# A change to a kernel

A Trainium2 kernel in Tile. Each change is traced through the code before it is run; then its result is given, and at the end why.

## The inputs

From the reference program:

~~~python
kernel_name = 'mk_gps_d1_gnn_r8_cf39e1'
~~~

The reference program's inputs, by name, type and shape:

~~~text
x: float32 [12500, 256]
src: int32 [200000]
dst: int32 [200000]
edge_weight: float32 [200000]
L0_gnn_W: float32 [256, 256]
L0_gnn_b: float32 [256]
L0_mix_Wqkv: float32 [1536, 256]
L0_mix_Wout: float32 [256, 512]
L0_mix_bout: float32 [256]
L0_ffn_gate_w: float32 [256, 8]
L0_ffn_gate_b: float32 [8]
L0_ffn_w1: float32 [8, 256, 1024]
L0_ffn_b1: float32 [8, 1024]
L0_ffn_w2: float32 [8, 1024, 256]
L0_ffn_b2: float32 [8, 256]
~~~

## The kernel

This version passes the check below. Parts that the changes do not touch are left out, as marked.

~~~python
from contextlib import ExitStack
import concourse.bass as bass
import concourse.tile as tile
from concourse import mybir
from concourse.bass import ds
from concourse._compat import with_exitstack
F32 = mybir.dt.float32
F32R = mybir.dt.float32r
BF = mybir.dt.bfloat16
I32 = mybir.dt.int32
AF = mybir.ActivationFunctionType
OP = mybir.AluOpType
AX = mybir.AxisListType
PSUM = bass.MemoryType.PSUM
DRAM = bass.MemoryType.DRAM
Off = bass.IndirectOffsetOnAxis
N, D, NE = 12500, 256, 200000
# ... lines 18 to 24 stand in the diff
R = 128
NT = -(-N // R)
RL = N - (NT - 1) * R
NS = -(-NB // 4) * 4
EB = 125
EC = NE // EB
# ... lines 31 to 41 stand in the diff
JR = 256
NOJOB = E * ES
RBR = NOJOB + JR
NJ = (N + 8 * (JR - 1)) // JR + 1
# ... lines 46 to 50 left out
def gps_layer(ctx: ExitStack, tc: tile.TileContext, x, src, dst, ew, gW, gb, Wqkv, Wout, bout,
              gate_w, gate_b, w1, b1, w2, b2, out):
    nc = tc.nc
    V, S, G, T, SY = nc.vector, nc.scalar, nc.gpsimd, nc.tensor, nc.sync
# ... lines 55 to 66 stand in the diff
    dif = cst.tile([128, 128], I32, name="dif")
    G.iota(dif, pattern=[[1, 128]], base=0, channel_multiplier=-1)
    ident = cst.tile([128, 128], F32, name="ident")
    V.tensor_scalar(ident, dif, 0.0, None, op0=OP.is_equal)
    identb = cst.tile([128, 128], BF, name="identb")
    V.tensor_copy(identb, ident)
    lows = cst.tile([128, 128], BF, name="lows")
    V.tensor_scalar(lows, dif, 0.0, None, op0=OP.is_gt)
    V.scalar_tensor_tensor(lows, identb, HOT, lows, op0=OP.mult, op1=OP.add)
    lowi = cst.tile([128, 128], BF, name="lowi")
    V.tensor_scalar(lowi, dif, 0.0, None, op0=OP.is_ge)
# ... lines 78 to 80 left out
    G.iota(iof, pattern=[[1, 128]], base=0, channel_multiplier=0, allow_small_or_imprecise_dtypes=True)
# ... lines 82 to 84 left out
    G.iota(ut_i, pattern=[[-1, CT], [1, CT + 1]], base=0, channel_multiplier=0)
    U = cst.tile([128, CT, CT + 1], BF, name="U")
    V.tensor_scalar(U, ut_i, 0.0, None, op0=OP.is_gt)
# ... lines 88 to 94 left out
    first = cst.tile([2, 1], F32, name="first")
# ... lines 96 to 105 left out
    def split(hi, lo, v):
        S.activation(hi, v, AF.Copy)
        V.tensor_tensor(lo, v, hi, op=OP.subtract)
    HL = ((0, 0), (0, 1), (1, 0))
    def mul3(p, lhs, rhs, first=True, last=True):
        for i, (h, k) in enumerate(HL):
            for c in range(2):
# ... lines 113 to 173 stand in the diff
    sbh = ep.tile([EB, EC], BF, name="sbh")
    wv = ep.tile([EB, EC], F32, name="wv")
    SY.dma_start(wv, ew.rearrange("(p c) -> p c", p=EB))
    with tc.tile_pool(name="ep0", bufs=1) as ep0:
        si = ep0.tile([EB, EC], I32, name="si")
# ... lines 179 to 184 left out
        V.tensor_scalar(sb, sf, 1.0 / B, -(B - 1) / (2 * B), op0=OP.mult, op1=OP.add)
        V.tensor_scalar(sb, sb, MAGIC, None, op0=OP.add)
        V.tensor_scalar(sb, sb, MAGIC, None, op0=OP.subtract)
        V.tensor_copy(sbh, sb)
# ... lines 189 to 203 stand in the diff
    O, Of, cc, oi, cb, Rm = {}, {}, {}, {}, {}, {}
    def wide(a, n):
        return a.rearrange("p (g t) -> p g t", t=4)[:, :, None, :].to_broadcast([EB, 4, n, 4])
    def sort_one(c):
        cs = slice(c * CT, (c + 1) * CT)
        O[c] = so.tile([EB, 4, NS, 4], BF, name="O", bufs=5)
# ... lines 210 to 216 stand in the diff
        cc[c] = so.tile([NS, CT], BF, name="cc")
# ... lines 218 to 233 stand in the diff
            pc = sps.tile([EB, 4, NS], F32, name="pc")
            T.matmul(pc, lows[:EB, :EB], O[c][:, g].rearrange("p s t -> p t s"), start=True, stop=False)
            for t in range(4):
                T.matmul(pc[:, t, :], cc[c][:, 4 * g + t:4 * g + t + 1].to_broadcast([NS, EB]),
                         identb[:NS, :NS], start=False, stop=(t == 3))
            S.activation(cb[c][:, g].rearrange("p s t -> p t s"), pc, AF.Relu, bias=nhot[:EB])
    def sort_rank(c):
# ... lines 241 to 246 left out
        with nc.allow_low_precision("one term of the sum is not zero"):
            V.tensor_reduce(rk.rearrange("p (g t) -> p g t", t=4), f4.rearrange("p g s t -> p g t s"),
                            axis=AX.X, op=OP.add)
        R = so.tile([EB, 4, RC, 4], BF, name="R")
# ... lines 251 to 260 left out
    def sort_place(c):
        pm = sps.tile([NS, RC, 2], F32, name="pq")
        for t in range(CT):
            T.matmul(pm, Of[c][:, t // 4, t % 4, :], Rm[c][:, t // 4, t % 4], start=(t == 0), stop=(t == CT - 1))
        ms = so.tile([NS, RC, 2], F32, name="ms", bufs=3)
# ... lines 266 to 272 stand in the diff
        for i in range(NCH + 5):
            if 0 <= i - 5 < NCH:
                sort_store(i - 5, ms.pop(i - 5))
            if i < NCH:
# ... lines 277 to 285 left out
            if i < NCH:
                pf[i] = sort_hot(i)
            if 0 <= i - 2 < NCH:
# ... lines 289 to 297 stand in the diff
                SY.dma_start(xg[g][:, :nb], x[g * R:(g + nb) * R].rearrange("(b p) d -> p b d", p=R))
                return
            V.memset(xg[g][:, nb - 1], 0.0)
# ... lines 301 to 310 stand in the diff
                V.bn_stats(st[:, b], xg[g][:, b])
            for b in range(nb):
# ... lines 313 to 368 stand in the diff
    aps = ctx.enter_context(tc.tile_pool(name="aps", bufs=1, space=PSUM))
    ml, gt, sel, acc, old = {}, {}, {}, {}, {}
    LEAD = 10
    now = dict(P=0.0, E=0.0, V=0.0, A=0.0)
    def spend(cost):
        for k, c in zip("EVA", cost):
            if c:
                now[k] = max(now[k], now["P"]) + c
    def fits(cost):
# ... lines 378 to 384 stand in the diff
                self.done = True
                return False
            if c is None:
                return False
# ... lines 389 to 442 stand in the diff
            select(k, i)
        for i in range(nt):
            q, r = divmod(i, GB * tb)
            if r == GB * tb // 2 and (q + 1) * GB < NB:
                lists(k, q + 1)
            if i + LEAD < nt:
# ... lines 449 to 474 stand in the diff
                sq[b] = at.tile([R, 16, DH], F32, name="sq")
            p = aps.tile([R, 512], F32, name="kvp", bufs=2)
            mul3(p, lambda h, c: xt[b][:, h, c, :], lambda h, c: WkvT[:, h, c, u * 512:(u + 1) * 512])
            S.activation(sq[b][:, u * 8:u * 8 + 8, :].rearrange("p a b -> p (a b)"), p, AF.Square)
            S.activation(kv[b][:, u], p, AF.Copy)
        def var(b):
            ss[b] = at.tile([R, 16], F32, name="ss")
            V.tensor_reduce(ss[b], sq.pop(b), axis=AX.X, op=OP.add)
            V.tensor_scalar(ss[b], ss[b], 1.0 / DH, EPS, op0=OP.mult, op1=OP.add)
            V.tensor_tensor(ss[b][:, :8], ss[b][:, :8], ss[b][:, 8:], op=OP.mult)
            S.activation(ss[b][:, :8], ss[b][:, :8], AF.Sqrt)
        def scale(b):
            s = ss.pop(b)
            V.reciprocal(s[:, :8], s[:, :8])
            v = kv[b][:, 1].rearrange("p (a b) -> p a b", a=8)
            V.tensor_tensor(v, v, s[:, :8, None].to_broadcast([R, 8, DH]), op=OP.mult)
        def dot(b, hh):
            for h in hh:
# ... lines 493 to 527 stand in the diff
            T.matmul(p, db[:, h, :], Wq[:, h, :], start=True, stop=True)
            S.activation(Tt[:, h, :], p, AF.Copy)
            yield (440, 0, 0)
        for c in range(2):
            p = aps.tile([128, D], F32, name="kvp", bufs=2)
            for h in range(4):
                T.matmul(p, Tt[:, h, c * 128:(c + 1) * 128], WoT[:, h, :], start=(h == 0), stop=(h == 3))
            split(Mw[:, 0, c, :], Mw[:, 1, c, :], p)
# ... lines 536 to 567 stand in the diff
    V.tensor_copy(bad, o2)
    ecst.close()
# ... lines 570 to 578 stand in the diff
                w_i = fb.tile([EB, 1], F32, name="w_i")
# ... lines 580 to 586 stand in the diff
                pe = fbp.tile([EB, EB], F32, name="pe")
                T.matmul(pe, s_f.to_broadcast([EB, EB]), ident[:EB, :EB], start=True, stop=True)
                eq = fb.tile([EB, EB], F32, name="eq")
                V.tensor_scalar(eq, pe, s_f, None, op0=OP.is_equal)
                pq = fbp.tile([EB, D], F32, name="pq")
                T.matmul(pq, eq, m, start=True, stop=True)
                low = fb.tile([EB, EB], F32, name="low")
                V.tensor_scalar(low, dif[:EB, :EB], 0.0, None, op0=OP.is_lt)
                V.tensor_tensor(low, low, eq, op=OP.mult)
                du = fb.tile([EB, 1], F32, name="du")
                V.tensor_reduce(du, low, axis=AX.X, op=OP.add)
                V.tensor_scalar(du, du, BIG, None, op0=OP.mult)
# ... lines 599 to 607 stand in the diff
    gwt = rp.tile([128, 2, E], F32, name="gwt", bufs=1)
    SY.dma_start(gwt, gate_w.rearrange("(a p) e -> p a e", p=128))
    gbt = rp.tile([128, E], F32, name="gbt", bufs=1)
    SY.dma_start(gbt, bcast(gate_b, 128, E))
# ... lines 612 to 615 left out
    base = rp.tile([128, E], F32, name="base", bufs=1)
    V.tensor_scalar(base, iof[:, :E], float(ES), -1.0, op0=OP.mult, op1=OP.add)
    tok = rp.tile([128, 1], F32, name="tok", bufs=1)
    G.iota(tok, pattern=[[1, 1]], base=1, channel_multiplier=1, allow_small_or_imprecise_dtypes=True)
    there = rp.tile([128, 1], F32, name="there", bufs=1)
    V.tensor_scalar(there, tok, float(RL), None, op0=OP.is_le)
    RG = 4
    NG = -(-NT // RG)
    A = {}
    snap = {}
    sent = [0]
    kept = [0]
    def bc(a):
        return a[:, :, None].to_broadcast([R, RG, E])
    def bce(a):
        return a[:R, None, :].to_broadcast([R, RG, E])
# ... lines 632 to 652 stand in the diff
        if j == 0:
            A["row", q] = rp.tile([R, RG, RW], F32, name="row", bufs=3)
            A["mv", q] = rp.tile([R, RG, 2], F32, name="rmv", bufs=3)
        row = A["row", q]
        V.tensor_tensor(row[:, j:j + 2, D:2 * D], A.pop(("py", i)), A.pop(("e", i)), op=OP.add)
        st = rp.tile([R, 2, 6], F32, name="rst")
        for b in range(2):
            V.bn_stats(st[:, b], row[:, j + b, D:2 * D])
        for b in range(2):
            V.bn_aggr(A["mv", q][:, j + b], st[:, b])
        if j + 2 == nr(q):
            n = nr(q)
            A["rs", q] = rp.tile([R, RG], F32, name="rrs")
            S.activation(A["rs", q][:, :n], A["mv", q][:, :n, 1], AF.Sqrt, bias=epsc[:R])
            if q == NG - 1:
                n -= 1
                SY.dma_start(out[(NT - 1) * R:], row[:RL, n, D:2 * D])
            SY.dma_start(out[q * RG * R:(q * RG + n) * R].rearrange("(b p) d -> p b d", p=R), row[:, :n, D:2 * D])
    def norm(q):
        rs, mv, row = A.pop(("rs", q)), A.pop(("mv", q)), A["row", q]
# ... lines 673 to 677 left out
    def turn(i):
        q, j = i // 2, i % 2 * 2
        p = A["pt", i] = cps.tile([128, 2, 2, R], F32, name="pl")
        for b in range(2):
            for c in range(2):
                T.transpose(p[:, b, c, :], A["row", q][:, j + b, c * 128:(c + 1) * 128], ident)
# ... lines 684 to 687 left out
        pl = A["pl", i] = cps.tile([R, 2, E], F32, name="pl")
# ... lines 689 to 702 left out
        V.tensor_reduce(mx, lg, axis=AX.X, op=OP.max)
        V.tensor_tensor(lg, lg, bc(mx), op=OP.subtract)
# ... lines 705 to 710 left out
        V.tensor_reduce(sm, lg, axis=AX.X, op=OP.add)
        V.reciprocal(sm, sm)
        V.tensor_tensor(lg, lg, bc(sm), op=OP.mult)
        V.tensor_reduce(pr, lg, axis=AX.X, op=OP.max)
        V.tensor_tensor(t3, lg, bc(pr), op=OP.is_equal)
        V.tensor_tensor(t3, t3, bce(rev), op=OP.mult)
        V.tensor_reduce(sm, t3, axis=AX.X, op=OP.max)
        oh = A["oh", q] = rp.tile([R, RG, E], F32, name="oh", bufs=3)
        V.tensor_tensor(oh, bce(rev), bc(sm), op=OP.is_equal)
# ... lines 720 to 740 left out
        V.tensor_tensor(t3, t3, oh, op=OP.mult)
        V.tensor_reduce(s, t3, axis=AX.X, op=OP.add)
        V.tensor_tensor(t3, oh, bce(lim), op=OP.mult)
        V.tensor_reduce(e_, t3, axis=AX.X, op=OP.add)
        V.tensor_tensor(e_, s, e_, op=OP.is_ge)
        si = A["si", q] = rp.tile([R, RG], I32, name="rsi", bufs=3)
        V.scalar_tensor_tensor(si, e_, BIG, s, op0=OP.mult, op1=OP.add)
# ... lines 748 to 751 left out
    def send(q, j):
        if not (0 <= q < NG and j < nr(q)):
            return
        G.indirect_dma_start(out=rb_d[:, :], out_offset=Off(ap=A["si", q][:, j:j + 1], axis=0),
                             in_=A["row", q][:, j], in_offset=None, bounds_check=NOJOB - 1, oob_is_err=False)
        now["P"] += 1045
        if j == nr(q) - 1:
            del A["si", q], A["row", q]
            sent[0] = q + 1
    def route_gen():
        npair = NT // 2
        def ready(i):
            return kept[0] * B >= min(N, 2 * (i + 1) * R) or kept[0] == NB
        for i in range(2):
            while not ready(i):
# ... lines 767 to 792 stand in the diff
                send(q - 2, 2 * j + 1)
            if 0 <= q - 1 < NG:
# ... lines 795 to 806 left out
    done = rp.tile([1, E], F32, name="done", bufs=1)
# ... lines 808 to 813 left out
    def choose(counts, n, last):
        def t(name, *sh):
            return rp.tile([1, *sh], F32, name=name)
# ... lines 817 to 819 left out
        V.tensor_tensor(av, counts, est, op=OP.subtract)
        V.tensor_scalar(av, av, float(CAP), float(JR - 1) if last else 0.0, op0=OP.min, op1=OP.add)
        V.tensor_scalar(av, av, 1.0 / JR, -(JR - 1) / (2.0 * JR), op0=OP.mult, op1=OP.add)
        V.tensor_scalar(av, av, MAGIC, None, op0=OP.add)
        V.scalar_tensor_tensor(av, av, MAGIC, done, op0=OP.subtract, op1=OP.subtract)
        V.tensor_tensor(x3, incl, av[:, None, :].to_broadcast([1, E, E]), op=OP.mult)
        V.tensor_reduce(pr, x3, axis=AX.X, op=OP.add)
        jj = iof[:1, :W]
        V.tensor_tensor(cm, pr[:, None, :].to_broadcast([1, W, E]), jj[:, :, None].to_broadcast([1, W, E]), op=OP.is_le)
        V.tensor_reduce(ej, cm, axis=AX.X, op=OP.add)
        V.tensor_tensor(w3, cm, pr[:, None, :].to_broadcast([1, W, E]), op=OP.mult)
        V.tensor_reduce(tj, w3, axis=AX.X, op=OP.max)
        V.tensor_tensor(w3, ej[:, :, None].to_broadcast([1, W, E]), iof[:1, None, :E].to_broadcast([1, W, E]), op=OP.is_equal)
        V.tensor_tensor(w3, w3, done[:, None, :].to_broadcast([1, W, E]), op=OP.mult)
        V.tensor_reduce(dj, w3, axis=AX.X, op=OP.add)
        V.tensor_tensor(dj, dj, tj, op=OP.subtract)
        V.tensor_tensor(dj, dj, jj, op=OP.add)
        job = rp.tile([1, 2, W], I32, name="job", bufs=3)
        V.tensor_scalar(tj, ej, float(ES), None, op0=OP.mult)
        V.scalar_tensor_tensor(tj, dj, float(JR), tj, op0=OP.mult, op1=OP.add)
        V.tensor_scalar(job[:, 0], tj, float(NOJOB), None, op0=OP.min)
        V.tensor_scalar(job[:, 1], ej, float(E - 1), None, op0=OP.min)
        V.tensor_tensor(pr, pr, av, op=OP.subtract)
        V.tensor_scalar(pr, pr, -1.0, float(n), op0=OP.mult, op1=OP.add)
        V.tensor_scalar(pr, pr, 0.0, None, op0=OP.max)
        V.tensor_tensor(pr, pr, av, op=OP.min)
        V.tensor_tensor(done, done, pr, op=OP.add)
# ... lines 847 to 849 left out
    fx = {}
    def job_load(n, job, k):
# ... lines 852 to 858 stand in the diff
        b2t = xp.tile([2, D], F32R, name="b2t", bufs=3)
        SY.dma_start(b2t.bitcast(F32), b2_d[ds(ev, 1)].rearrange("e h d -> (e h) d"))
        JB[n] = dict(rt=rt, ev=ev, b1=b1t, b2=b2t)
# ... lines 862 to 868 left out
    def w_part(n, k, p, lo):
        j = JB[n]
        if k == 1:
            if p == 0 and not lo:
                j["w1"] = fx["pool"].tile([128, 2, 2, F], F32R, name="w1h", bufs=1)
# ... lines 874 to 879 left out
    def half(lo, h, l, v):
        if lo:
            V.tensor_tensor(l, v, h, op=OP.subtract)
        else:
            S.activation(h, v, AF.Copy)
# ... lines 885 to 887 left out
        p = j["px"] = aps.tile([128, 2, 2, 128], F32, name="dots")
# ... lines 889 to 898 left out
        j["ph", p] = ph = aps.tile([128, 2, JR], F32, name="kvp", bufs=2)
# ... lines 900 to 911 left out
    def job_down(n, p):
        j = JB[n]
        if p == 0:
            j["py"] = aps.tile([128, 2, D], F32, name="acc")
# ... lines 916 to 927 left out
    def job_out(n, i):
        j = JB[n]
        xp = fx["pool"]
        y, rt = j["y"][:, i], j["rt"][:, i]
        if i == 0:
            j["u"] = xp.tile([128, 2, D], F32, name="u")
            j["tj"] = xp.tile([128, 2], I32, name="tj")
            ti = xp.tile([128, 2], F32, name="ti")
            V.tensor_scalar(ti, j["rt"][:, :, 2 * D + 1], 0.0, BIG, op0=OP.is_equal, op1=OP.mult)
# ... lines 937 to 945 stand in the diff
        V.tensor_tensor(u, u, rt[:, D:2 * D], op=OP.add)
    def job_put(n, i):
        j = JB[n]
        G.indirect_dma_start(out=out, out_offset=Off(ap=j["tj"][:, i:i + 1], axis=0), in_=j["u"][:, i], in_offset=None,
# ... lines 950 to 953 left out
    def job_gen():
# ... lines 955 to 972 left out
        for t in range(-12, 8 * NJ + 20):
# ... lines 974 to 1002 left out
            m, r = divmod(t - 1, 8)
            if r < 4 and is_job(m):
# ... lines 1005 to 1011 stand in the diff
                w_load(m, 2, r)
            if r >= 4 and is_job(m + 1):
                while not load(m + 1):
                    yield None
# ... lines 1016 to 1018 left out
    def work(limit):
        n = 0
        while n < limit and fits((1, 1, 1)):
            n += 1
            if not ag.done:
                if ag.step():
                    continue
                if ag.done:
                    wcst.close()
                    fx["stack"] = ctx.enter_context(ExitStack())
                    fx["pool"] = fx["stack"].enter_context(tc.tile_pool(name="xp", bufs=2, side="right"))
                continue
            p = rg.step()
            if fits((1, 1, 1)):
# ... lines 1033 to 1042 stand in the diff
        work(4)
_INS = ["x", "src", "dst", "edge_weight", "L0_gnn_W", "L0_gnn_b", "L0_mix_Wqkv", "L0_mix_Wout", "L0_mix_bout",
        "L0_ffn_gate_w", "L0_ffn_gate_b", "L0_ffn_w1", "L0_ffn_b1", "L0_ffn_w2", "L0_ffn_b2"]
# ... lines 1046 to 1060 left out
~~~

## The check

Each version is built for the chip and then run in the instruction-level simulator with its race detector on. The run must end, and the outputs must be finite and agree with the reference within bounds. A version can fail by a data race, a semaphore race, a deadlock, NaN or inf, wrong values, a read of memory that it has not written, or a refusal by the build. The simulator fills memory that was never written with NaN and refuses most reads of bytes that still belong to an earlier tile. Tile gives a tile its slot at its first write; tiles of one tag take their slots in the order in which the code first writes them, while other ready work may be reordered; a deadlock over slots is found when the kernel is built.

## Change 1, to the kernel above

~~~diff
--- before.py
+++ after.py
@@ -18,7 +18,7 @@
 H, DH = 8, 64
 E, F, CAP = 8, 1024, 1954
 EPS = 1e-5
-B = 118
+B = 115
 NB = -(-N // B)
 NL = N - (NB - 1) * B
 NP = NB * B
@@ -31,11 +31,11 @@
 CT = 16
 NCH = EC // CT
 RC = 48
-CH = (28, NCH - 28)
-TB = (5, 12)
-LCAP = tuple(t * 128 for t in TB)
-LROW = tuple(c + RC for c in LCAP)
-LRR = tuple(-(-NS * r // (64 * RC)) * 64 * RC for r in LROW)
+CH = (0, 16, 46, NCH)
+TB = (0, 2, 6, 16)
+LCAP = TB[-1] * 128
+LROW = LCAP + RC
+LRR = -(-NS * LROW // (64 * RC)) * 64 * RC
 GB = 12
 RW = 2 * D + 2
 ES = 2048
@@ -55,12 +55,12 @@
     ctx.enter_context(tc.manual_schedule())
     cst = ctx.enter_context(tc.tile_pool(name="cst", bufs=1))
     dram = ctx.enter_context(tc.tile_pool(name="dram", bufs=1, space=DRAM))
-    z_d = dram.tile([NT * R, D], F32, name="z_d")
-    e1_d = dram.tile([NP, D], F32, name="e1_d")
+    xn_d = dram.tile([NT * R, D], F32, name="xn_d")
+    h_d = dram.tile([NP, D], F32, name="h_d")
     b1_d = dram.tile([E, 128, F // 128], F32, name="b1_d")
     b2_d = dram.tile([E, 2, D], F32, name="b2_d")
     xt_d = dram.tile([NT, 128, 4 * R], F32, name="xt_d")
-    L_d = [dram.tile([LRR[k] // RC, 2 * RC], F32, name=f"L{k}_d") for k in range(2)]
+    L_d = dram.tile([LRR // RC, 2 * RC], F32, name="L_d")
     rb_d = dram.tile([RBR, RW], F32, name="rb_d")
     def bcast(ap, p, n, off=0):
         return bass.AP(tensor=ap.tensor, offset=ap.offset + off, ap=[[0, p], [1, n]])
@@ -113,61 +113,16 @@
                 T.matmul(p, lhs(h, c), rhs(k, c), start=(first and i == 0 and c == 0), stop=(last and i == 2 and c == 1))
     Mw = cst.tile([128, 2, 2, D], F32R, name="Mw")
     ga = ctx.enter_context(tc.tile_pool(name="ga", bufs=2))
-    zr = ga.tile([128, 1024], F32, name="zr", bufs=1)
+    zr = ga.tile([128, 512], F32, name="zr", bufs=1)
     G.memset(zr, 0.0)
     def zero_fill(v):
         v = v.rearrange("a b -> (a b)").rearrange("(p q) -> p q", p=128)
         per = v.shape[1]
-        for q in range(0, per, 1024):
-            n = min(per, q + 1024) - q
+        for q in range(0, per, 512):
+            n = min(per, q + 512) - q
             SY.dma_start(v[:, q:q + n], zr[:, :n])
             yield
-    wcst = ctx.enter_context(ExitStack())
-    wp = wcst.enter_context(tc.tile_pool(name="wp", bufs=1, side="right"))
-    WgT = wp.tile([128, 2, 2, D], F32R, name="WgT")
-    WkvT = wp.tile([128, 2, 2, 2 * H * DH], F32R, name="WkvT")
-    WoT = wp.tile([128, 4, D], F32, name="WoT")
-    Wq = wp.tile([128, 4, D], F32, name="Wq")
-    with tc.tile_pool(name="pw", bufs=2) as pw, tc.tile_pool(name="pwp", bufs=2, space=PSUM) as pwp:
-        wg = pw.tile([128, 2, D], F32, name="wg")
-        SY.dma_start(wg, gW.rearrange("(a p) c -> p a c", p=128))
-        SY.dma_start(Wq, Wqkv[0:512].rearrange("(a p) c -> p a c", p=128))
-        wo = pw.tile([128, 2, 512], F32, name="wo")
-        SY.dma_start(wo, Wout.rearrange("(a p) c -> p a c", p=128))
-        cent = pw.tile([128, 128], F32, name="cent")
-        V.tensor_copy(cent, ident)
-        for h in range(2):
-            hs = slice(h * 64, h * 64 + 64)
-            V.tensor_scalar(cent[hs, hs], cent[hs, hs], -1.0 / DH, None, op0=OP.add)
-        wkv = pw.tile([128, 8, D], F32, name="wkv")
-        SY.dma_start(wkv, Wqkv[512:1536].rearrange("(a p) c -> p a c", p=128))
-        for a in range(2):
-            p = pwp.tile([128, 2, 128], F32, name="p")
-            for c in range(2):
-                T.transpose(p[:, c, :], wg[:, a, c * 128:(c + 1) * 128], ident)
-            split(WgT[:, 0, :, a * 128:(a + 1) * 128], WgT[:, 1, :, a * 128:(a + 1) * 128], p)
-        for a in range(4):
-            p = pwp.tile([128, 2, 128], F32, name="p")
-            for c in range(2):
-                T.transpose(p[:, c, :], wo[:, c, a * 128:(a + 1) * 128], ident)
-            S.activation(WoT[:, a, :], p.rearrange("p a b -> p (a b)"), AF.Copy)
-        for a in range(8):
-            p = pwp.tile([128, 2, 128], F32, name="p")
-            for c in range(2):
-                T.matmul(p[:, c, :], wkv[:, a, c * 128:(c + 1) * 128], cent, start=True, stop=True)
-            split(WkvT[:, 0, :, a * 128:(a + 1) * 128], WkvT[:, 1, :, a * 128:(a + 1) * 128], p)
-        b1r = pw.tile([E * F // 128, 128], F32, name="b1r")
-        SY.dma_start(b1r, b1.rearrange("e (f p) -> (e f) p", p=128))
-        pb = pwp.tile([128, 2, 128], F32, name="p")
-        T.transpose(pb[:, 0, :64], b1r, ident[:64, :64])
-        b1t = pw.tile([128, E, F // 128], F32, name="b1t")
-        S.activation(b1t.rearrange("p a b -> p (a b)"), pb[:, 0, :64], AF.Copy)
-        SY.dma_start(b1_d.rearrange("e p f -> p e f"), b1t)
-        b2r = pw.tile([E, D], F32, name="b2r")
-        SY.dma_start(b2r, b2)
-        b2h = pw.tile([E, 2, D], F32R, name="b2h")
-        split(b2h[:, 0], b2h[:, 1], b2r)
-        SY.dma_start(b2_d, b2h.bitcast(F32))
+    WgT = cst.tile([128, 2, 2, D], F32R, name="WgT")
     ecst = ctx.enter_context(ExitStack())
     ep = ecst.enter_context(tc.tile_pool(name="ep", bufs=1))
     key = ep.tile([EB, EC], F32, name="key")
@@ -189,15 +144,22 @@
         V.scalar_tensor_tensor(sf, sb, -float(B), sf, op0=OP.mult, op1=OP.add)
         V.tensor_copy(key, di)
         V.scalar_tensor_tensor(key, key, 128.0, sf, op0=OP.mult, op1=OP.add)
-    for k in range(2):
-        for _ in zero_fill(L_d[k]):
-            pass
-    cnt = cst.tile([NS, 4], F32, name="cnt")
+    for _ in zero_fill(L_d):
+        pass
+    cnt = cst.tile([NS, 2], F32, name="cnt")
     V.memset(cnt, 0.0)
-    lbase = cst.tile([NS, 2], F32, name="lbase")
-    for k in range(2):
-        G.iota(lbase[:, k:k + 1], pattern=[[1, 1]], base=0, channel_multiplier=2 * LROW[k],
-               allow_small_or_imprecise_dtypes=True)
+    lbase = cst.tile([NS, 1], F32, name="lbase")
+    G.iota(lbase, pattern=[[1, 1]], base=0, channel_multiplier=2 * LROW, allow_small_or_imprecise_dtypes=True)
+    wcst = ctx.enter_context(ExitStack())
+    wp = wcst.enter_context(tc.tile_pool(name="wp", bufs=1, side="right"))
+    WkvT = wp.tile([128, 2, 2, 2 * H * DH], F32R, name="WkvT")
+    WoT = wp.tile([128, 4, D], F32, name="WoT")
+    Wq = wp.tile([128, 4, D], F32, name="Wq")
+    wg = wp.tile([128, 2, D], F32, name="wg")
+    wo = wp.tile([128, 2, 512], F32, name="wo")
+    wkv = wp.tile([128, 8, D], F32, name="wkv")
+    b1r = wp.tile([E * F // 128, 128], F32, name="b1r")
+    b2r = wp.tile([E, D], F32, name="b2r")
     scst = ecst.enter_context(ExitStack())
     so = scst.enter_context(tc.tile_pool(name="so", bufs=2))
     sps = scst.enter_context(tc.tile_pool(name="sps", bufs=2, space=PSUM, side="right"))
@@ -210,7 +172,6 @@
         V.tensor_tensor(O[c], io4[:EB, None, :NS].to_broadcast([EB, 4, NS, 4]), wide(sbh[:, cs], NS),
                         op=OP.is_equal)
     def sort_hot(c):
-        k = int(c >= CH[0])
         pf = sps.tile([NS, CT + 1], F32, name="pq")
         for t in range(CT):
             T.matmul(pf, O[c][:, t // 4, :, t % 4], U[:EB, t, :], start=(t == 0), stop=(t == CT - 1))
@@ -218,16 +179,14 @@
         S.activation(cc[c], pf[:, :CT], AF.Copy)
         oi[c] = so.tile([NS, 1], I32, name="oi", bufs=6)
         of = so.tile([NS, 1], F32, name="of")
-        V.tensor_scalar(of, cnt[:, 0:1], float(LCAP[k]), 2.0, op0=OP.min, op1=OP.mult)
-        V.tensor_add(oi[c], of, lbase[:, k:k + 1])
+        V.tensor_scalar(of, cnt[:, 0:1], float(LCAP), 2.0, op0=OP.min, op1=OP.mult)
+        V.tensor_add(oi[c], of, lbase)
         return pf
     def sort_sum(c, pf):
         V.tensor_add(cnt[:, 0:1], cnt[:, 0:1], pf[:, CT:CT + 1])
         V.tensor_tensor(cnt[:, 1:2], cnt[:, 1:2], pf[:, CT:CT + 1], op=OP.max)
-        if c == CH[0] - 1 or c == NCH - 1:
-            k = int(c >= CH[0])
-            V.tensor_copy(cnt[:, 2 + k:3 + k], cnt[:, 0:1])
-            V.memset(cnt[:, 0:1], 0.0)
+        if c + 1 in CH[1:-1]:
+            V.tensor_scalar(cnt[:, 0:1], cnt[:, 0:1], 128.0 * TB[CH.index(c + 1)], None, op0=OP.max)
     def sort_count(c):
         cb[c] = so.tile([EB, 4, NS, 4], BF, name="cb")
         for g in range(4):
@@ -266,7 +225,7 @@
         S.activation(ms, pm, AF.Copy)
         return ms
     def sort_store(c, ms):
-        G.indirect_dma_start(out=L_d[int(c >= CH[0])][:, :], out_offset=Off(ap=oi.pop(c)[:, :1], axis=1),
+        G.indirect_dma_start(out=L_d[:, :], out_offset=Off(ap=oi.pop(c)[:, :1], axis=1),
                              in_=ms.rearrange("p a b -> p (a b)"), in_offset=None)
     def sort_gen():
         pf, ms = {}, {}
@@ -289,9 +248,9 @@
                 sort_rank(i - 2)
             yield max(0, i - 4)
     sg = sort_gen()
-    with tc.tile_pool(name="zp", bufs=2) as zp, tc.tile_pool(name="zps", bufs=2, space=PSUM) as zps:
-        xg, mv, rs, xn, zs, pt, px = {}, {}, {}, {}, {}, {}, {}
-        def z_load(g):
+    with tc.tile_pool(name="zp", bufs=2) as zp:
+        xg, mv, rs, xn = {}, {}, {}, {}
+        def ln_load(g):
             nb = min(4, NT - g)
             xg[g] = zp.tile([R, 4, D], F32, name="xg", bufs=3)
             if g + nb < NT:
@@ -301,10 +260,8 @@
             if nb > 1:
                 SY.dma_start(xg[g][:, :nb - 1], x[g * R:(NT - 1) * R].rearrange("(b p) d -> p b d", p=R))
             SY.dma_start(xg[g][:RL, nb - 1], x[(NT - 1) * R:])
-        def z_stats(g):
+        def ln_stats(g):
             nb = min(4, NT - g)
-            if g + 8 < NT:
-                z_load(g + 8)
             st = zp.tile([R, 4, 6], F32, name="st")
             mv[g] = zp.tile([R, 4, 2], F32, name="mv")
             for b in range(nb):
@@ -313,56 +270,43 @@
                 V.bn_aggr(mv[g][:, b], st[:, b])
             rs[g] = zp.tile([R, 2, 4], F32, name="rs")
             S.activation(rs[g][:, 0, :nb], mv[g][:, :nb, 1], AF.Sqrt, bias=epsc[:R])
-        def z_norm(g):
+        def ln_norm(g):
             nb = min(4, NT - g)
             r = rs.pop(g)
             V.reciprocal(r[:, 0, :nb], r[:, 0, :nb])
             V.scalar_tensor_tensor(r[:, 1, :nb], mv.pop(g)[:, :nb, 0], -1.0, r[:, 0, :nb], op0=OP.mult, op1=OP.mult)
-            xn[g] = zp.tile([R, 4, D], F32, name="xn")
+            xn = zp.tile([R, 4, D], F32, name="xn")
             for b in range(nb):
-                S.activation(xn[g][:, b], xg[g][:, b], AF.Identity, bias=r[:, 1, b:b + 1], scale=r[:, 0, b:b + 1])
+                S.activation(xn[:, b], xg[g][:, b], AF.Identity, bias=r[:, 1, b:b + 1], scale=r[:, 0, b:b + 1])
             xg.pop(g)
-            zs[g] = zp.tile([R, 4, D], F32, name="zs")
-        def z_turn(b):
-            p = zps.tile([128, 2, R], F32, name="pt")
-            for c in range(2):
-                T.transpose(p[:, c, :], xn[b // 4 * 4][:, b % 4, c * 128:(c + 1) * 128], ident[:R, :R])
-            pt[b] = zp.tile([128, 2, 2, R], F32R, name="xt", bufs=5)
-            S.activation(pt[b][:, 0], p, AF.Copy)
-            px[b] = p
-        def z_low(b):
-            V.tensor_tensor(pt[b][:, 1], px.pop(b), pt[b][:, 0], op=OP.subtract)
-            SY.dma_start(xt_d[b], pt[b].rearrange("p h a b -> p (h a b)").bitcast(F32))
-        def z_mul(b):
-            g, j = b // 4 * 4, b % 4
-            pz = zps.tile([R, D], F32, name="pz")
-            t = pt.pop(b)
-            mul3(pz, lambda h, c: t[:, h, c, :], lambda h, c: WgT[:, h, c, :])
-            S.activation(zs[g][:, j], pz, AF.Copy)
-            if b == NT - 1 or j == 3:
-                nb = min(4, NT - g)
-                SY.dma_start(z_d[g * R:(g + nb) * R].rearrange("(b p) d -> p b d", p=R), zs[g][:, :nb])
-        def z_gen():
-            z_load(0)
-            z_load(4)
-            for i in range(NT + 9):
-                if i % 4 == 0 and i < NT:
-                    z_stats(i)
-                if i % 4 == 2 and 0 <= i - 2 < NT:
-                    z_norm(i - 2)
-                if 0 <= i - 8 < NT:
-                    z_mul(i - 8)
-                if 0 <= i - 6 < NT:
-                    z_low(i - 6)
-                if 0 <= i - 5 < NT:
-                    z_turn(i - 5)
+            SY.dma_start(xn_d[g * R:(g + nb) * R].rearrange("(b p) d -> p b d", p=R), xn[:, :nb])
+        def ln_gen():
+            ln_load(0)
+            ln_load(4)
+            for g in range(0, NT + 4, 4):
+                if g < NT:
+                    if g + 8 < NT:
+                        ln_load(g + 8)
+                    ln_stats(g)
                 yield
-        zg = z_gen()
+                if 0 <= g - 4 < NT:
+                    ln_norm(g - 4)
+                yield
+        zg = ln_gen()
+        next(zg)
+        for a, v in ((wg, gW.rearrange("(a p) c -> p a c", p=128)), (wo, Wout.rearrange("(a p) c -> p a c", p=128)),
+                     (Wq, Wqkv[0:512].rearrange("(a p) c -> p a c", p=128)),
+                     (wkv, Wqkv[512:1536].rearrange("(a p) c -> p a c", p=128)),
+                     (b1r, b1.rearrange("e (f p) -> (e f) p", p=128)), (b2r, b2)):
+            SY.dma_start(a, v)
+        sdone0 = lns = 0
         for k in sg:
-            next(zg, None)
-            next(zg, None)
-            if k == CH[0]:
+            sdone0 += 1
+            if k == CH[1]:
                 break
+            while lns < 56 * sdone0 / (2 * CH[1]):
+                lns += 1
+                next(zg, None)
         for _ in zg:
             pass
     at = wcst.enter_context(tc.tile_pool(name="at", bufs=2, side="right"))
@@ -378,7 +322,7 @@
         return all(now[k] <= now["P"] + 1500 for k, c in zip("EVA", cost) if c)
     class Stream:
         def __init__(self, gen):
-            self.gen, self.cost, self.done = gen, (0, 0, 0), False
+            self.gen, self.done = gen, False
         def step(self):
             c = next(self.gen, "end")
             if c == "end":
@@ -389,54 +333,57 @@
             spend(c)
             return True
     def lists(k, q):
-        tb = TB[k]
+        tb = TB[k + 1] - TB[k]
         ng = min(GB, NB - q * GB)
-        mt = ml[k, "mt", q] = ga.tile([128, GB, tb, 2], F32, name="mt", padded_shape=[128, GB, max(TB), 2])
-        lv = bass.AP(tensor=L_d[k].tensor, offset=L_d[k].offset + q * GB * LROW[k] * 2,
-                     ap=[[2 * tb, 128], [2 * LROW[k], ng], [1, 2 * tb]])
+        mt = ml[k, "mt", q] = ga.tile([128, GB, tb, 2], F32, name="mt", padded_shape=[128, GB, max(TB[2] - TB[1], TB[3] - TB[2]), 2])
+        lv = bass.AP(tensor=L_d.tensor, offset=L_d.offset + (q * GB * LROW + TB[k] * 128) * 2,
+                     ap=[[2 * tb, 128], [2 * LROW, ng], [1, 2 * tb]])
         SY.dma_start(mt[:, :ng].rearrange("p a b c -> p a (b c)"), lv)
-        ki = ga.tile([128, GB, tb], I32, name="ki", padded_shape=[128, GB, max(TB)])
+        ki = ga.tile([128, GB, tb], I32, name="ki", padded_shape=[128, GB, max(TB[2] - TB[1], TB[3] - TB[2])])
         V.tensor_copy(ki[:, :ng], mt[:, :ng, :, 0])
-        ds_ = ml[k, "dst", q] = ga.tile([128, GB, tb], I32, name="dsti", padded_shape=[128, GB, max(TB)])
+        ds_ = ml[k, "dst", q] = ga.tile([128, GB, tb], I32, name="dsti", padded_shape=[128, GB, max(TB[2] - TB[1], TB[3] - TB[2])])
         V.tensor_scalar(ds_[:, :ng], ki[:, :ng], 7, None, op0=OP.logical_shift_right)
         V.tensor_scalar(ki[:, :ng], ki[:, :ng], 127, None, op0=OP.bitwise_and)
-        sl = ml[k, "sl", q] = ga.tile([128, GB, tb], F32, name="sl", padded_shape=[128, GB, max(TB)])
+        sl = ml[k, "sl", q] = ga.tile([128, GB, tb], F32, name="sl", padded_shape=[128, GB, max(TB[2] - TB[1], TB[3] - TB[2])])
         V.tensor_copy(sl[:, :ng], ki[:, :ng])
     def fetch(k, i):
-        b, t = divmod(i, TB[k])
+        b, t = divmod(i, TB[k + 1] - TB[k])
         q, j = divmod(b, GB)
         gt[i] = ga.tile([128, D], F32, name="g", bufs=LEAD + 2)
-        G.indirect_dma_start(out=gt[i], out_offset=None, in_=z_d[:, :],
+        G.indirect_dma_start(out=gt[i], out_offset=None, in_=xn_d[:, :],
                              in_offset=Off(ap=ml[k, "dst", q][:, j, t:t + 1], axis=0))
         now["P"] = max(now["P"], now["E"] - 8000, now["V"] - 8000) + 1045
     def select(k, i):
-        b, t = divmod(i, TB[k])
+        b, t = divmod(i, TB[k + 1] - TB[k])
         q, j = divmod(b, GB)
         sel[i] = ga.tile([128, B], F32, name="s1", bufs=5)
         V.tensor_scalar(sel[i], iof[:, :B], ml[k, "sl", q][:, j, t:t + 1], ml[k, "mt", q][:, j, t, 1:2],
                         op0=OP.is_equal, op1=OP.mult)
         spend((0, 160, 0))
-    def load_old(k, b):
-        old[b] = ga.tile([B, D], F32, name="old", bufs=4)
+    def rows_of(v, p):
+        n = min(2, NB - 2 * p)
+        return v[2 * p * B:(2 * p + n) * B].rearrange("(b r) d -> r b d", r=B), n
+    def load_old(k, p):
+        if k and 2 * p < NB:
+            old[p] = ga.tile([B, 2, D], F32, name="old", bufs=3)
+            v, n = rows_of(h_d, p)
+            SY.dma_start(old[p][:, :n], v)
+    def keep(k, p):
+        v, n = rows_of(h_d, p)
+        e = ga.tile([B, 2, D], F32, name="new")
+        a = acc.pop(p)
         if k:
-            SY.dma_start(old[b], e1_d[b * B:(b + 1) * B])
-            return
-        nb = B
-        if b == NB - 1:
-            nb = NL
-            V.memset(old[b], 0.0)
-        SY.dma_start(old[b][:nb], x[b * B:b * B + nb])
-    def keep(b):
-        e = ga.tile([B, D], F32, name="new", bufs=3)
-        V.tensor_tensor(e, acc.pop(b), old.pop(b), op=OP.add)
-        SY.dma_start(e1_d[b * B:(b + 1) * B], e)
-        spend((0, 340, 0))
+            V.tensor_tensor(e[:, :n], a[:, :n], old.pop(p)[:, :n], op=OP.add)
+            spend((0, 600, 0))
+        else:
+            S.activation(e[:, :n], a[:, :n], AF.Copy)
+            spend((0, 0, 550))
+        SY.dma_start(v, e[:, :n])
     def gather(k, pool, nacc, beside):
-        tb = TB[k]
+        tb = TB[k + 1] - TB[k]
         nt = NB * tb
         lists(k, 0)
         load_old(k, 0)
-        load_old(k, 1)
         for i in range(LEAD):
             fetch(k, i)
         for i in range(2):
@@ -449,26 +396,67 @@
                 fetch(k, i + LEAD)
             if i + 2 < nt:
                 select(k, i + 2)
-            b, t = divmod(i, tb)
+            p, t = divmod(i, 2 * tb)
             if t == 0:
-                if b + 2 < NB:
-                    load_old(k, b + 2)
-                acc[b] = pool.tile([B, D], F32, name="acc", bufs=nacc)
-            T.matmul(acc[b], sel.pop(i), gt.pop(i), start=(t == 0), stop=(t == tb - 1))
+                load_old(k, p + 1)
+                acc[p] = pool.tile([B, 2, D], F32, name="acc", bufs=nacc)
+            T.matmul(acc[p][:, t // tb], sel.pop(i), gt.pop(i), start=(t % tb == 0), stop=(t % tb == tb - 1))
             spend((440, 0, 0))
-            if nacc == 1 and t == tb - 1:
-                keep(b)
-            if nacc > 1 and t == 1 and b:
-                keep(b - 1)
+            if nacc == 1 and (t == 2 * tb - 1 or i == nt - 1):
+                keep(k, p)
+            if nacc > 1 and t == 1 and p:
+                keep(k, p - 1)
             beside(i, nt)
         if nacc > 1:
-            keep(NB - 1)
+            keep(k, (NB - 1) // 2)
     def attn_gen():
+        cent = wp.tile([128, 128], F32, name="cent")
+        V.tensor_copy(cent, ident)
+        for h in range(2):
+            hs = slice(h * 64, h * 64 + 64)
+            V.tensor_scalar(cent[hs, hs], cent[hs, hs], -1.0 / DH, None, op0=OP.add)
+        for a in range(8):
+            p = aps.tile([128, 2, 128], F32, name="kvp", bufs=2)
+            for c in range(2):
+                T.matmul(p[:, c, :], wkv[:, a, c * 128:(c + 1) * 128], cent, start=True, stop=True)
+            split(WkvT[:, 0, :, a * 128:(a + 1) * 128], WkvT[:, 1, :, a * 128:(a + 1) * 128], p)
+            yield (440, 400, 400)
+        for a in range(2):
+            p = aps.tile([128, 2, 128], F32, name="kvp", bufs=2)
+            for c in range(2):
+                T.transpose(p[:, c, :], wg[:, a, c * 128:(c + 1) * 128], ident)
+            split(WgT[:, 0, :, a * 128:(a + 1) * 128], WgT[:, 1, :, a * 128:(a + 1) * 128], p)
+            yield (250, 400, 400)
+        for a in range(4):
+            p = aps.tile([128, 2, 128], F32, name="kvp", bufs=2)
+            for c in range(2):
+                T.transpose(p[:, c, :], wo[:, c, a * 128:(a + 1) * 128], ident)
+            S.activation(WoT[:, a, :], p.rearrange("p a b -> p (a b)"), AF.Copy)
+            yield (250, 0, 400)
+        pb = aps.tile([128, 2, 128], F32, name="kvp", bufs=2)
+        T.transpose(pb[:, 0, :64], b1r, ident[:64, :64])
+        b1t = wp.tile([128, E, F // 128], F32, name="b1t")
+        S.activation(b1t.rearrange("p a b -> p (a b)"), pb[:, 0, :64], AF.Copy)
+        SY.dma_start(b1_d.rearrange("e p f -> p e f"), b1t)
+        b2h = wp.tile([E, 2, D], F32R, name="b2h")
+        split(b2h[:, 0], b2h[:, 1], b2r)
+        SY.dma_start(b2_d, b2h.bitcast(F32))
+        yield (150, 300, 500)
         dots = aps.tile([128, 4, 128], F32, name="dots")
-        xt, sq, kv, ss = {}, {}, {}, {}
+        xa, xt, px, sq, kv, ss = {}, {}, {}, {}, {}, {}
         def load(b):
-            xt[b] = at.tile([128, 2, 2, R], F32R, name="axt", bufs=4)
-            SY.dma_start(xt[b].rearrange("p h a b -> p (h a b)").bitcast(F32), xt_d[b])
+            xa[b] = at.tile([R, D], F32, name="xa", bufs=4)
+            SY.dma_start(xa[b], xn_d[b * R:(b + 1) * R])
+        def turn(b):
+            p = px[b] = aps.tile([128, 2, R], F32, name="kvp", bufs=2)
+            a = xa.pop(b)
+            for c in range(2):
+                T.transpose(p[:, c, :], a[:, c * 128:(c + 1) * 128], ident)
+            xt[b] = at.tile([128, 2, 2, R], F32R, name="axt", bufs=3)
+            S.activation(xt[b][:, 0], p, AF.Copy)
+        def low(b):
+            V.tensor_tensor(xt[b][:, 1], px.pop(b), xt[b][:, 0], op=OP.subtract)
+            SY.dma_start(xt_d[b], xt[b].rearrange("p h a r -> p (h a r)").bitcast(F32))
         def half(b, u):
             if u == 0:
                 kv[b] = at.tile([R, 2, 512], F32, name="kv", bufs=3)
@@ -493,35 +481,40 @@
                 hs = slice(h * 128, h * 128 + 128)
                 T.matmul(dots[:, h, :], kv[b][:, 0, hs], kv[b][:, 1, hs], start=(b == 0 and h == 0),
                          stop=(b == NT - 1 and h == 3), skip_group_check=True)
+        def is_tile(b):
+            return 0 <= b < NT
         load(0)
         load(1)
-        for i in range(NT + 2):
+        for i in range(NT + 3):
             if i + 2 < NT:
                 load(i + 2)
-            if i < NT:
-                half(i, 0)
+            if is_tile(i):
+                turn(i)
+                yield (250, 0, 300)
+            if is_tile(i - 1):
+                half(i - 1, 0)
+            if is_tile(i):
+                low(i)
+            yield (1330, 340, 1050)
+            if is_tile(i - 2):
+                var(i - 2)
+            if is_tile(i - 3):
+                dot(i - 3, (0, 1))
+            yield (440, 1300, 100)
+            if is_tile(i - 1):
+                half(i - 1, 1)
             yield (1330, 0, 1050)
-            if 0 <= i - 1 < NT:
-                var(i - 1)
-            yield (0, 1300, 100)
-            if 0 <= i - 2 < NT:
-                dot(i - 2, (0, 1))
-            yield (440, 0, 0)
-            if i < NT:
-                half(i, 1)
-            yield (1330, 0, 1050)
-            if 0 <= i - 1 < NT:
-                scale(i - 1)
-            yield (0, 650, 0)
-            if 0 <= i - 2 < NT:
-                dot(i - 2, (2, 3))
-            yield (440, 0, 0)
-        db = at.tile([128, 4, 128], F32, name="db", bufs=1)
+            if is_tile(i - 2):
+                scale(i - 2)
+            if is_tile(i - 3):
+                dot(i - 3, (2, 3))
+            yield (440, 650, 0)
+        db = at.tile([128, 4, 128], F32, name="sq")
         V.memset(db, 0.0)
         for u in range(2):
             us = slice(u * 64, u * 64 + 64)
             S.activation(db[us, :, us], dots[us, :, us], AF.Copy, scale=1.0 / N)
-        Tt = at.tile([128, 4, D], F32, name="Tt", bufs=1)
+        Tt = at.tile([128, 4, D], F32, name="kv", bufs=3)
         yield (0, 0, 0)
         for h in range(4):
             p = aps.tile([128, D], F32, name="kvp", bufs=2)
@@ -536,32 +529,33 @@
             yield (1750, 300, 300)
     ag = Stream(attn_gen())
     zrg = zero_fill(rb_d)
-    left = 2 * (NCH + 5) - 2 * (CH[0] + 5)
-    sdone = [0]
-    def beside_first(i, n):
-        if i % 4 == 0:
+    left = [2 * (CH[k + 1] + 5) for k in range(3)]
+    sdone = [sdone0]
+    def beside_sort(k, i, n):
+        if i % 3 == 0:
             next(zrg, None)
-        while sdone[0] < left * (i + 1) / n:
+        w0, w1 = left[k], left[k + 1]
+        while sdone[0] < w0 + (w1 - w0) * (i + 1) / n:
             sdone[0] += 1
             next(sg, None)
             spend((1600, 1300, 3400) if sdone[0] % 2 else (3400, 3700, 200))
         while not ag.done and fits((1, 1, 1)):
             if not ag.step():
                 break
-    gather(0, aps, 1, beside_first)
+    for k in range(2):
+        gather(k, aps, 1, lambda i, n: beside_sort(k, i, n))
     for g in (sg, zrg):
         for _ in g:
             pass
-    ov = so.tile([NS, 3], F32, name="ov")
+    ov = so.tile([NS, 2], F32, name="ov")
     V.tensor_scalar(ov[:, 0:1], cnt[:, 1:2], float(RC), None, op0=OP.is_gt)
-    for k in range(2):
-        V.tensor_scalar(ov[:, k + 1:k + 2], cnt[:, 2 + k:3 + k], float(LCAP[k]), None, op0=OP.is_gt)
-    po = sps.tile([3, NS], F32, name="pq")
+    V.tensor_scalar(ov[:, 1:2], cnt[:, 0:1], float(LCAP), None, op0=OP.is_gt)
+    po = sps.tile([2, NS], F32, name="pq")
     T.matmul(po, ov, ident[:NS, :NS], start=True, stop=True)
-    o1 = so.tile([3, 1], F32, name="o1")
+    o1 = so.tile([2, 1], F32, name="o1")
     V.tensor_reduce(o1, po, axis=AX.X, op=OP.max)
-    po2 = sps.tile([1, 3], F32, name="pq")
-    T.matmul(po2, o1, ident[:3, :3], start=True, stop=True)
+    po2 = sps.tile([1, 2], F32, name="pq")
+    T.matmul(po2, o1, ident[:2, :2], start=True, stop=True)
     o2 = so.tile([1, 1], F32, name="o2")
     V.tensor_reduce(o2, po2, axis=AX.X, op=OP.max)
     bad = cst.tile([1, 1], I32, name="bad")
@@ -570,9 +564,9 @@
     badv = nc.values_load(bad[0:1, 0:1], min_val=0, max_val=1)
     with tc.If(badv > 0):
         with tc.tile_pool(name="fb", bufs=1) as fb, tc.tile_pool(name="fbp", bufs=1, space=PSUM) as fbp:
-            for _ in zero_fill(L_d[1]):
-                pass
-            SY.dma_start(e1_d[:N], x)
+            for v in (L_d, h_d):
+                for _ in zero_fill(v):
+                    pass
             with tc.For_i(0, EC) as i:
                 s_i = fb.tile([EB, 1], I32, name="s_i")
                 d_i = fb.tile([EB, 1], I32, name="d_i")
@@ -580,7 +574,7 @@
                 for t, a in ((s_i, src), (d_i, dst), (w_i, ew)):
                     SY.dma_start(t, a.rearrange("(c p) -> c p", p=EB)[ds(i, 1), :].rearrange("c p -> p c"))
                 m = fb.tile([EB, D], F32, name="m")
-                G.indirect_dma_start(out=m, out_offset=None, in_=z_d[:, :], in_offset=Off(ap=d_i[:, :1], axis=0))
+                G.indirect_dma_start(out=m, out_offset=None, in_=xn_d[:, :], in_offset=Off(ap=d_i[:, :1], axis=0))
                 V.tensor_scalar(m, m, w_i, None, op0=OP.mult)
                 s_f = fb.tile([EB, 1], F32, name="s_f")
                 V.tensor_copy(s_f, s_i)
@@ -599,9 +593,9 @@
                 w_x = fb.tile([EB, 1], I32, name="w_x")
                 V.tensor_tensor(w_x, du, s_f, op=OP.add)
                 cur = fb.tile([EB, D], F32, name="cur")
-                G.indirect_dma_start(out=cur, out_offset=None, in_=e1_d[:, :], in_offset=Off(ap=s_i[:, :1], axis=0))
+                G.indirect_dma_start(out=cur, out_offset=None, in_=h_d[:, :], in_offset=Off(ap=s_i[:, :1], axis=0))
                 V.tensor_add(cur, cur, pq)
-                G.indirect_dma_start(out=e1_d[:, :], out_offset=Off(ap=w_x[:, :1], axis=0), in_=cur, in_offset=None,
+                G.indirect_dma_start(out=h_d[:, :], out_offset=Off(ap=w_x[:, :1], axis=0), in_=cur, in_offset=None,
                                      bounds_check=N - 1, oob_is_err=False)
     rp = ctx.enter_context(tc.tile_pool(name="rp", bufs=2))
     cps = ctx.enter_context(tc.tile_pool(name="cps", bufs=1, space=PSUM))
@@ -632,21 +626,32 @@
     def nr(q):
         return min(RG, NT - q * RG)
     def load_pair(i):
-        A["xt", i] = rp.tile([128, 2, 2, 2, R], F32R, name="xt", bufs=3)
+        A["xt", i] = rp.tile([128, 2, 2, 2, R], F32R, name="xt")
         SY.dma_start(A["xt", i].rearrange("p b h a r -> p b (h a r)").bitcast(F32),
                      xt_d[2 * i:2 * i + 2].rearrange("b p f -> p b f"))
-        e = A["e", i] = rp.tile([R, 2, D], F32, name="e", bufs=3)
-        if 2 * i + 2 < NT:
-            SY.dma_start(e, e1_d[2 * i * R:(2 * i + 2) * R].rearrange("(b p) d -> p b d", p=R))
-            return
-        V.memset(e[:, 1], 0.0)
-        SY.dma_start(e[:, 0], e1_d[2 * i * R:(2 * i + 1) * R])
-        SY.dma_start(e[:RL, 1], e1_d[(2 * i + 1) * R:N])
+        for k, v in (("h", h_d), ("e", x)):
+            e = A[k, i] = rp.tile([R, 2, D], F32, name=k, bufs=2 if k == "h" else 3)
+            if 2 * i + 2 < NT:
+                SY.dma_start(e, v[2 * i * R:(2 * i + 2) * R].rearrange("(b p) d -> p b d", p=R))
+                continue
+            V.memset(e[:, 1], 0.0)
+            SY.dma_start(e[:, 0], v[2 * i * R:(2 * i + 1) * R])
+            SY.dma_start(e[:RL, 1], v[(2 * i + 1) * R:N])
+    def turn_h(i):
+        h = A.pop(("h", i))
+        p = A["ph", i] = cps.tile([128, 2, 2, R], F32, name="pl")
+        for b in range(2):
+            for c in range(2):
+                T.transpose(p[:, b, c, :], h[:, b, c * 128:(c + 1) * 128], ident)
+    def turned_h(i):
+        ht = A["ht", i] = rp.tile([128, 2, 2, 2, R], F32R, name="ht")
+        split(ht[:, 0], ht[:, 1], A.pop(("ph", i)))
     def mix(i):
         py = A["py", i] = cps.tile([R, 2, D], F32, name="py")
-        xt = A.pop(("xt", i))
+        xt, ht = A.pop(("xt", i)), A.pop(("ht", i))
         for b in range(2):
             mul3(py[:, b], lambda h, c: xt[:, b, h, c, :], lambda h, c: Mw[:, h, c, :], last=False)
+            mul3(py[:, b], lambda h, c: ht[:, h, b, c, :], lambda h, c: WgT[:, h, c, :], first=False, last=False)
             T.matmul(py[:, b], ones2[:, :R], bhl, start=False, stop=True)
     def stat(i):
         q, j = i // 2, i % 2 * 2
@@ -767,26 +772,34 @@
                 yield None
             load_pair(i)
             yield (0, 0, 0)
+        turn_h(0)
+        yield (500, 0, 0)
+        turned_h(0)
+        yield (0, 600, 600)
         for q in range(NG + 2):
             for j in range(2):
                 i, k = 2 * q + j, 2 * (q - 1) + j
                 prev = 0 <= k < npair
                 if i < npair:
+                    mix(i)
+                    yield (2800, 0, 0)
+                send(q - 2, 2 * j)
+                if i + 1 < npair:
+                    turn_h(i + 1)
+                    yield (500, 0, 0)
+                    turned_h(i + 1)
+                if i < npair:
+                    stat(i)
+                    yield (0, 2100, 600)
                     if i + 2 < npair:
                         while not ready(i + 2):
                             yield None
                         load_pair(i + 2)
-                    mix(i)
-                    yield (1560, 0, 0)
                 if prev:
                     turn(k)
-                    send(q - 2, 2 * j)
-                    yield (250, 0, 0)
+                    yield (500, 0, 0)
                     turned(k)
-                if i < npair:
-                    stat(i)
-                    yield (0, 1500, 600)
-                if prev:
+                    yield (0, 0, 600)
                     logit(k)
                     yield (120, 0, 0)
                     bias(k)
@@ -852,7 +865,7 @@
         rv = nc.sync.value_load(job[0:1, 0, k:k + 1], min_val=0, max_val=NOJOB)
         ev = nc.sync.value_load(job[0:1, 1, k:k + 1], min_val=0, max_val=E - 1)
         xp = fx["pool"]
-        rt = xp.tile([128, 2, RW], F32, name="rt", bufs=4)
+        rt = xp.tile([128, 2, RW], F32, name="rt", bufs=3)
         SY.dma_start(rt, rb_d[ds(rv, JR)].rearrange("(a p) c -> p a c", p=128))
         b1t = xp.tile([128, 8], F32, name="b1t", bufs=3)
         SY.dma_start(b1t, b1_d[ds(ev, 1)].rearrange("e p f -> p (e f)"))
@@ -937,9 +950,9 @@
             V.scalar_tensor_tensor(j["tj"], j["rt"][:, :, 2 * D + 1], -1.0, ti, op0=OP.add, op1=OP.add)
         u = j["u"][:, i]
         V.tensor_scalar(u, y, FMAX, 1.0e4, op0=OP.is_gt, op1=OP.mult)
-        v = xp.tile([128, D], F32, name="v")
+        v = xp.tile([128, D], F32, name="v", bufs=1)
         V.tensor_scalar(v, y, -FMAX, -1.0e4, op0=OP.is_lt, op1=OP.mult)
-        fin = xp.tile([128, D], I32, name="fin")
+        fin = xp.tile([128, D], I32, name="fin", bufs=1)
         V.tensor_scalar(fin, y, 0.0, 0.0, op0=OP.mult, op1=OP.is_equal)
         V.tensor_tensor(u, u, v, op=OP.add)
         V.copy_predicated(u, fin, y)
@@ -1005,7 +1018,7 @@
                 h_part(m, r, False)
             if s == 0 and is_job(n - 1):
                 y_part(n - 1)
-            if s >= 5:
+            if s == 7:
                 load(n + 2)
             m, r = divmod(t + 4, 8)
             if r < 4 and is_job(m):
@@ -1033,10 +1046,9 @@
                 p = jg.step() or p
             return
     def beside_second(i, n):
-        tb = TB[1]
-        kept[0] = max(0, (i - 1) // tb)
+        kept[0] = i // (2 * (TB[3] - TB[2])) * 2
         work(4)
-    gather(1, cps, 2, beside_second)
+    gather(2, cps, 2, beside_second)
     kept[0] = NB
     while not (rg.done and jg.done):
         now["P"] += 1045
~~~

### Trace

**Step 1, the hunks in order.**
- `B = 115`: NB = 109, NP = 12535, NS = 112.
- `CH`, `TB`: three phases over one list tensor; LCAP 2048, LROW 2096, LRR 236544.
- DRAM: `xn_d` and `h_d` replace `z_d` and `e1_d`; one `L_d`.
- `zr` halves. Weight preparation moves from `pw`/`pwp` into `attn_gen`; `WgT` moves to `cst`, raw weights to `wp`.
- `cnt`, `lbase` and `sort_sum` use one running counter with a floor at phase ends.
- The z pass becomes a layer-norm pass that writes `xn_d`.
- `lists`, `fetch`, `select` take `TB[k + 1] - TB[k]`; `gather` uses accumulator pairs [B, 2, D].
- `attn_gen` transposes xn itself (tags `xa`, `axt`, `kvp`) and writes `xt_d`.
- The overflow test has two columns; the fallback uses `h_d`.
- Routing adds `turn_h`, `turned_h` and a second product with `WgT`.
- `rt`, `v`, `fin` get fewer buffers; the load condition becomes `s == 7`; `kept[0]` gets a new formula.

**Step 2, the list counter.** Does a phase read slots that are stored later? NCH = 100, and `CH[1:-1]` is (16, 46). At c = 15 the floor is 128·TB[1] = 256, at c = 45 it is 128·TB[2] = 768. Chunk 16 therefore starts at slot 256 or above, and phase 0 reads slots 0 to 255. The expected count after 16 chunks is 32000/109 ≈ 294, so the excess lies in slots that phase 1 reads. After all chunks a bucket holds about 1835 plus small gaps, below 2048. The break at `k == CH[1]` comes with i = 20, whose store was chunk 15. `left` = 42, 102, 210 matches 2·(CH+5). The value of the middle yield is left out, but the store precedes both yields. Closed by `if c + 1 in CH[1:-1]`.

**Step 3, addresses.** The `lists` view starts at (q·12·2096 + TB[k]·128)·2, with partition step 2·tb and bucket step 2·2096, so it covers exactly 128·tb slots. The largest base is 2·2096·111 = 465312, exact in fp32. `L_d` is [4928, 96], 473088 floats against 112·4192 = 469504 needed. `zero_fill` gives 3696 per partition for `L_d` and 25070 for `h_d`, both whole. The key stays below 128 in its low part, since 114 < 128.

**Step 4, PSUM.** `pc` is [EB, 4, 112] fp32 = 1792 bytes, one bank. `acc` is 2·256·4 = 2048 bytes, one bank. Does the second half's start destroy the first half? For tb = 2 the starts come at t = 0 and t = 2. The Trainium skill's PSUM page says that the first matmul clears bits over the bank, not data, and the first half has finished its group by then. Banks: `aps` has kvp 2, acc 1, dots 1, and `sps` has pq 2, pc 2: eight. In the last phase `cps` takes acc 2, pl 1, py 1 beside `aps`' four: eight again.

**Step 5, slots in attention.** At iteration i, `turn(i)` takes one `kvp`, `half(i - 1, 0)` the other, and `low(i)` releases the first before `half(i - 1, 1)`. `kv` holds i-1, i-2, i-3 with three buffers. `sq` holds i-1 and i-2 with two. `db` fits the `sq` slot (2 KiB in 4), and `Tt` equals `kv` at 4 KiB. `xa` has four and needs three. No cycle appears here.

**Step 6, accumulator pairs.** With 109 buckets, p = 54 has n = 1. `rows_of` gives rows 12420 to 12534, inside NP. `load_old(k, 55)` does nothing, since 110 < 109 is false. In the last phase `old` holds p-1, p, p+1 at t = 0, exactly three buffers. The final `keep(k, 54)` is issued after the loop.

**Step 7, routing operands.** `ht` is [128, 2, 2, 2, R], indexed h, b, c, which agrees with `split(ht[:, 0], ht[:, 1], ...)`. `h` rows past N are set by the memset of e[:, 1]. `WgT` is written in `attn_gen`, which `work` requires to be done before `rg.step()`. The tag `pl` serves `turn_h`, `turn`, `logit` and `place`, each consumed before the next. `split` takes one PSUM input on VectorE, which is legal.

**Step 8, is `h_d` final when routing loads it?** `gather(2, cps, 2, beside_second)` issues keeps late:

`if nacc > 1 and t == 1 and p: keep(k, p - 1)`

then `beside(i, nt)`. Here tb = 10, so a pair takes 20 trips.
- i = 0: kept 0.
- i = 21: p = 1, t = 1, `keep(2, 0)` issued, kept = 2. Right.
- i = 40: p = 2, t = 0. No keep runs, and only pair 0 has been issued. But `kept[0] = i // 20 * 2` = 4, which claims rows 0 to 459.
- i = 41: `keep(2, 1)` writes rows 230 to 459.

The removed formula `max(0, (i - 1) // tb)` raised the count only at t = 1. The new one raises it one trip early at every pair, for example at i = 400, where 40 blocks are claimed and pair 19 is still in `acc`.

**Step 9, can the early claim be used?** `ready(i)` asks for `kept[0] * B >= min(N, 2 * (i + 1) * R)`. For pair 0, 256 rows need kept·115 ≥ 256: kept = 2 gives 230, kept = 4 gives 460. A poll at trip 40 would pass and load rows 230 to 255, whose `keep` comes later. In general the first p with 230p ≥ 256(i+1) has 230(p-1) < 256(i+1), so every threshold crossing accepted at t = 0 includes rows of the unissued pair. Tile orders a read against writes traced before it, and the later `keep` becomes a write after the read. The load thus takes the sums that phase 1 left: written and ordered, but without phase 2's edges, about half of all.

**Step 10, does a poll fall on t = 0?** `work(4)` runs each trip when `fits` holds. Attention may occupy the first pairs, so trip 40 itself may go unpolled. Afterwards routing needs roughly 4 µs of TensorE per pair of tiles, against 256/230·20·1045 ns ≈ 23 µs of gathering. It may then catch up and sit in `while not ready(i + 2): yield None`. A None adds no cost of its own, though expert jobs can make `fits` false on some trips. Over up to 49 crossings a t = 0 poll is very likely to be hit. Nothing else holds the load back.

**Step 11, remaining places.** The fallback zeroes `L_d` and `h_d` before refilling, and phase 2 then adds zeros. The `rt`, `s == 7` and job lines rest partly on omitted code and are not decided. The SBUF total cannot be formed from the printed lines.

**Step 12, weighing.** The fault at `kept[0] = i // (2 * (TB[3] - TB[2])) * 2` would give finite stale rows of `h_d` to mix, norm and routing, with no race, since dependencies follow program order. The error would be large for the affected rows. No printed line shows an earlier build failure or deadlock; a space refusal is the remaining alternative. The forecast is wrong values.

Verdict before the run: it gives wrong values (chance of passing: 7 in 100).

### Result

The version deadlocked.

~~~text
DeadlockException: Deadlock detected!
Tile xg_1638 (needed by I-1639, InstMemset from kernel.py::259) is waiting for a slot of tag 'xg' (without tag= or offset=, a tile's tag is its name) of pool 'zp' (bufs=3); all of that tag's slots are held by xg_1443, xg_1503, xg_1578.
If the tiles on a line above must be live at the same time, raise bufs= for their tag or give some of them another tag.
  line 1069, in kernel: with tile.TileContext(nc) as tc:
~~~

## Trying a fix

The trace passed over this fault. The message says that xg_1638, first written by the memset at line 259, waits for an `xg` slot; xg_1443, xg_1503 and xg_1578 hold all three. Only the last group, g = 96, takes `V.memset(xg[g][:, nb - 1], 0.0)`. `ln_gen` loads it at g = 88, before `ln_norm(84)`, while groups 84, 88 and 92 are live. VectorE waits at the memset, and the `reciprocal` of `ln_norm(84)`, needed to free a slot, stands behind it. Earlier groups waited only on the DMA queue. The change set this off with `ln_load(g + 8)` ahead of `ln_norm(g - 4)`. The repair norms first; moving the load adds no space, where a fourth buffer would. Separately, step 8's early `kept[0]` claim is mended: `keep` runs at t == 1.

~~~diff
--- before.py
+++ after.py
@@ -286,10 +286,10 @@
             for g in range(0, NT + 4, 4):
                 if g < NT:
-                    if g + 8 < NT:
-                        ln_load(g + 8)
                     ln_stats(g)
                 yield
                 if 0 <= g - 4 < NT:
                     ln_norm(g - 4)
+                if g + 8 < NT:
+                    ln_load(g + 8)
                 yield
         zg = ln_gen()
@@ -1047,5 +1047,5 @@
             return
     def beside_second(i, n):
-        kept[0] = i // (2 * (TB[3] - TB[2])) * 2
+        kept[0] = max(0, (i - 1) // (2 * (TB[3] - TB[2])) * 2)
         work(4)
     gather(2, cps, 2, beside_second)
~~~

At g = 88 group 84 is normed before group 96 asks for its slot, so at most three `xg` tiles are live and the memset waits only on earlier work. No tile grows. The pair count now rises at i = 21, 41 and so on, after `keep` is traced, so routing cannot load stale rows. The remaining risk is a later deadlock that this one hid, or a fault in left-out lines; the printed tags count out. Chance of passing: 80 in 100.

The patched version passed the check.

The run confirms that the deadlock is gone; the patched version was not run on a chip. Moving the load cures the fault for the check. It gives up asking for a group before `ln_stats(g)`. Raising `bufs=3` of `xg` would be another place, with space not shown. The `kept[0]` hunk was not run alone, so neither its need nor its effect is proven; it holds routing back one trip per pair.

## Why change 1 failed

The rule comes from the message and the stated slot behaviour: a tile asks for its slot at its first write, and when all slots of its tag are held, that write must not stand, on an engine that works in program order, before work on which the release of a slot depends. Here `ScalarE` reads `xg` last, but its activations wait for the `reciprocal` behind the memset on VectorE. That `tc.manual_schedule()` sets this order is inferred from its name and from the deadlock. Before the change, `z_norm(i - 2)` ran at i = g + 2, ahead of the load in the next `z_stats`.

On a chip. The build stops while the instructions are being ordered, so no program exists and nothing reaches a chip.

The trace in hindsight. No step visited `ln_gen`. Step 1 listed the layer-norm pass, step 5 counted slots only in attention, and step 12's sentence that no printed line shows an earlier build failure or deadlock is false. Counting `xg` as `kv` and `xa` were counted gives four live tiles against `bufs=3` from g = 4 on. Asking which engine makes the first write of each load then separates the harmless DMA from the memset.

Steps 8 and 9 count correctly: `kept[0]` claims a pair one trip before its `keep`. The first build stopped before any values existed, and the patched version mends that line. Step 10's "very likely" rests on a poll at t = 0 of a crossing, without a trace of `fits` and the streams.

To carry over. When a rewritten software pipeline moves a load ahead of the step that frees its buffer, count the live tiles of that tag. If they exceed the buffers, check for every trip, the edge trips included, whether the first write stands on an in-order engine ahead of any work that the release of the slot depends on, directly or through another engine.
